# A change to a kernel

A Trainium2 kernel in raw Bass. Each change is traced through the code before it is run; then its result is given, and at the end why.

## The inputs

From the reference program:

~~~python
kernel_name = 'mk_metaformer_d2_conv_nhwc128_r2_1d9582'
~~~

The reference program's inputs, by name, type and shape:

~~~text
x: float32 [1, 128, 128, 64]
L0_conv_mask: float32 [1, 128, 128]
L0_conv_gamma: float32 [64]
L0_conv_beta: float32 [64]
L0_conv_Wq: float32 [64, 128]
L0_conv_Wk: float32 [64, 128]
L0_conv_Wv: float32 [64, 128]
L0_conv_Wb: float32 [64, 4]
L0_conv_Wu: float32 [64, 128]
L0_conv_bu: float32 [128]
L0_conv_Wo: float32 [128, 64]
L0_conv_bo: float32 [64]
L0_ffn_W: float32 [64, 64]
L0_ffn_V: float32 [64, 64]
L0_ffn_gamma: float32 [64]
L0_ffn_beta: float32 [64]
L1_conv_in_w: float32 [256, 64]
L1_conv_conv_w: float32 [128, 4]
L1_conv_conv_b: float32 [128]
L1_conv_x_w: float32 [36, 128]
L1_conv_dt_w: float32 [128, 4]
L1_conv_dt_b: float32 [128]
L1_conv_A_log: float32 [128, 16]
L1_conv_D: float32 [128]
L1_conv_out_w: float32 [64, 128]
L1_ffn_router_w: float32 [64, 8]
L1_ffn_router_b: float32 [8]
L1_ffn_expert_w: float32 [8, 64, 64]
L1_ffn_expert_b: float32 [8, 64]
~~~

## The kernel

This version passes the check below. Parts that the changes do not touch are left out, as marked.

~~~python
import numpy as np
from contextlib import ExitStack
import concourse.bass as bass
from concourse import mybir
F32 = mybir.dt.float32
BF16 = mybir.dt.bfloat16
I32 = mybir.dt.int32
ACT = mybir.ActivationFunctionType
ALU = mybir.AluOpType
AX = mybir.AxisListType
S = 128
Q = 128
D = 64
T = S * Q
GR = 4
GT = GR * Q
# ... lines 17 to 20 left out
def need(eng, sem, count):
    if not (isinstance(count, int) and count <= 0):
        eng.wait_ge(sem, count)
class Chain:
    def __init__(self, eng, sem):
        self.eng, self.sem, self.n = eng, sem, 0
# ... lines 27 to 30 left out
def rows_of_half(eng, dst, xT, g, landed):
    for a in range(2):
        eng.dma_start(dst.rearrange("d (p a q) -> d p a q", a=2, q=Q)[:, :, a, :],
# ... lines 34 to 39 left out
class Core:
    def __init__(self, nc, ctx):
        self.nc, self.used = nc, []
        def sb(name, shape, dt=F32):
            return ctx.enter_context(nc.sbuf_tensor(name, shape, dt))
        self.x = sb("x_tok", [Q, S, D])
        self.ident = sb("ident", [128, 128])
        self.one = sb("one_col", [128, 1])
    def sem(self, name):
        self.used.append(self.nc.alloc_semaphore(name=name))
        return self.used[-1]
# ... lines 51 to 54 left out
def identity_stage(nc, c):
    with ExitStack() as ctx:
        blank = c.sem("id_blank")
        made = c.sem("id_made")
        block = ctx.enter_context(nc.Block())
        @block.gpsimd
        def _(pool):
            nc.gpsimd.memset(c.ident[:, :], 0.0).then_inc(blank, 1)
            nc.gpsimd.memset(c.one[:, :], 1.0).then_inc(made, 1)
            pool.wait_ge(blank, 1)
            nc.gpsimd.affine_select(out=c.ident[:, :], in_=c.ident[:, :], compare_op=ALU.not_equal, fill=1.0,
# ... lines 66 to 74 stand in the diff
    GPC = 1 if paired else R // GR
    wide = 2 if twice else halves
    with ExitStack() as ctx:
        def sb(n, shape):
            return ctx.enter_context(nc.sbuf_tensor(name + n, shape, F32))
        cen = sb("_cen", [Q, RING, halves, R, D])
        out = sb("_out", [Q, RING, R // 2 if paired else R, 2, D])
        sq = sb("_sq", [Q, 2, CR, D])
        total, squares, std = sb("_sum", [Q, RING, CR]), sb("_squares", [Q, RING, CR]), sb("_std", [Q, RING, CR])
        add = sb("_add", [Q, 1])
        ps = ctx.enter_context(nc.psum_tensor(name + "_ps", [128, RING, GT], F32))
        sem = lambda n: c.sem(name + n)
        summed, centred, squared, spread, rooted, inverted, scaled, turned, taken, set_, more = (
            sem("_" + n) for n in ("summed", "centred", "squared", "spread", "rooted", "inverted", "scaled", "turned",
                                   "taken", "set", "more"))
        loaded = [sem("_loaded%d" % j) for j in range(RING)] if load is not None else None
        block = ctx.enter_context(nc.Block())
        rows = c.x[:, :, :].rearrange("q (a s) d -> q a s d", a=halves)
        part = lambda k: rows[:, :, bass.ds(k * R, R), :]
        each = lambda t: t.rearrange("q (a r b) -> q a r b", a=halves, b=1).to_broadcast([Q, halves, R, D])
        by_half = lambda t: t.rearrange("q (a r) -> q a r", a=halves)
        shaped = lambda t: t.rearrange("q (a r) d -> q a r d", a=halves)
        def run(eng, step, unrolled=False):
            def body(i, has):
                for j in range(RING):
                    step(i, i * RING + j, j, has(j))
            body(0, lambda j: lambda lag: lag <= j)
            body(1, lambda j: lambda lag: lag <= RING + j)
            if unrolled:
                for i in range(2, NCH // RING):
                    body(i, lambda j: lambda lag: True)
            else:
                with eng.Fori(2, NCH // RING) as i:
                    body(i, lambda j: lambda lag: True)
            for d in range(LAGS):
                step(None, NCH + d, d, lambda lag: LAGS >= lag > d)
        @block.sync
        def _(sp):
            if load is not None:
                source = load.rearrange("q (a s) d -> q a s d", a=halves)
                def piece(i, j):
                    need(sp, loaded[j], 16 * halves * i)
                    k = i * RING + j
                    for a in range(halves):
                        sp.dma_start(part(k)[:, a, :, :], source[:, a, bass.ds(k * R, R), :]).then_inc(loaded[j], 16)
# ... lines 120 to 124 left out
            if more_loads is not None:
                sp.wait_ge(more, more_loads(sp, more))
            if keep is not None:
                keep(sp, taken)
        @block.vector
        def _(dve):
            def step(i, k, j, has):
                if has(0):
                    if load is not None:
                        dve.wait_ge(loaded[j], 16 * halves * (i + 1))
                    need(dve, centred, k - RING + 1)
                    nc.vector.reduce_sum(by_half(total[:, j, :]), part(k), AX.X).then_inc(summed, 1)
                if has(2):
                    dve.wait_ge(rooted, k - 1)
                    need(dve, scaled, k - 2 - RING + 1)
                    nc.vector.reciprocal(std[:, (j - 2) % RING, :], std[:, (j - 2) % RING, :]).then_inc(inverted, 1)
                if has(0):
                    dve.wait_ge(summed, k + 1)
                    need(dve, scaled, k - RING + 1)
                    nc.vector.scalar_tensor_tensor(out=cen[:, j, :, :, :], in0=each(total[:, j, :]), scalar=-1.0 / D,
                                                   in1=part(k), op0=ALU.mult, op1=ALU.add).then_inc(centred, 1)
                if has(1):
# ... lines 147 to 153 stand in the diff
                if has(0):
                    act.wait_ge(centred, k + 1)
                    need(act, spread, k - 1)
                    nc.scalar.activation(shaped(sq[:, j % 2, :, :]), cen[:, j, :, :, :], ACT.Square).then_inc(squared, 1)
                if has(1):
                    b = (j - 1) % RING
                    act.wait_ge(spread, k)
                    need(act, scaled, k - RING)
                    nc.scalar.activation(std[:, b, :], squares[:, b, :], ACT.Sqrt, bias=add[:, :],
                                         scale=var_scale / D).then_inc(rooted, 1)
                if has(3):
                    for b in range(GPC):
                        g = (k - 3) * GPC + b
                        act.wait_ge(turned, g + 1)
                        slot = ((j - 3) * GPC + b) % RING
                        at = ((j - 3) * GPC + b) // RING
                        turn = g // RING if i is None else GPC * i + at
                        evacuate(*((g, ps[:, slot, :], slot, turn) if keep is not None else
                                   (g, ps[:, slot, :]))).then_inc(taken, 1)
            act.wait_ge(set_, 1)
            run(act, step)
        @block.gpsimd
        def _(pool):
            def step(i, k, j, has):
                if has(2):
                    b = (j - 2) % RING
                    pool.wait_ge(inverted, k - 1)
                    pool.wait_ge(squared, k - 1)
                    need(pool, turned, GPC * (k - 2 - RING + 1))
                    shape = [Q, R, wide, D]
                    rstd = std[:, b, :].rearrange("q (a r z) -> q r a z", a=halves, z=1).to_broadcast(shape)
                    src = cen[:, b, :, :, :].rearrange("q a r d -> q r a d")
                    dst = (out[:, b, :, 0:wide, :] if not paired else
                           out[:, b, :, :, :].rearrange("q p a d -> q (p a) d").rearrange("q r (z d) -> q r z d", z=1))
# ... lines 188 to 193 stand in the diff
                pool.wait_ge(set_, 1 + more_sets(set_))
        @block.tensor
        def _(pe):
            def step(i, k, j, has):
                if has(2):
                    slot = (j - 2) % RING
                    pe.wait_ge(scaled, k - 1)
                    for b in range(GPC):
                        need(pe, taken, (k - 2) * GPC + b - RING + 1)
                        bank = ps[:, ((j - 2) * GPC + b) % RING, :]
                        for r in range(GR):
                            block_in = out[:, slot, b * GR + r, :, :].rearrange("q a d -> q (a d)")
                            if plain:
                                ins = nc.tensor.matmul(bank[:, r * Q:(r + 1) * Q], lhsT=block_in, rhs=c.ident[:, :],
                                                       start=True, stop=True)
                            else:
                                ins = nc.tensor.transpose(bank[:, r * Q:(r + 1) * Q], block_in, c.ident[:, :])
                        ins.then_inc(turned, 1)
                if use is not None and has(4):
                    for b in range(GPC):
# ... lines 214 to 222 stand in the diff
                    nc.tensor.matmul(ps[:, 0, 0:Q], lhsT=c.ident[:, :], rhs=c.ident[:, :], start=True, stop=True)
def attention_stage(nc, c, A, x_in):
    with ExitStack() as ctx:
        def sb(name, shape, dt=F32):
            return ctx.enter_context(nc.sbuf_tensor(name, shape, dt))
        xT = sb("at_xT", [128, T // 2])
        xg = sb("at_xg", [128, 4, GT])
        wq, wk = sb("at_wq", [128, 128]), sb("at_wk", [128, 128])
        wvu = sb("at_wvu", [128, 256])
        wb = sb("at_wb", [128, 2 * HEADS])
# ... lines 233 to 239 left out
        def load_weights(sp, loaded):
            n = 0
            for dst, src in ((wq[0:D, :], A["Wq"]), (wk[0:D, :], A["Wk"]), (wvu[0:D, 0:128], A["Wv"]),
# ... lines 243 to 245 left out
                sp.dma_start(dst, src).then_inc(loaded, 16)
                n += 16
            return n
        def set_constants(done):
            nc.gpsimd.memset(ones[:, :], 1.0).then_inc(done, 1)
# ... lines 251 to 272 left out
        with ExitStack() as bctx:
            pairs = bctx.enter_context(nc.psum_tensor("at_pairs", [Q, S, HEADS], F32))
            paired = c.sem("at_paired")
            def evacuate(g, ps):
                return nc.scalar.activation(xT[:, bass.ds(g * GT, GT)], ps, ACT.Identity, bias=beta[:, :],
# ... lines 278 to 283 left out
            norm_stage(nc, c, "at_n", 1.0 + 1e-5, 1e-5 * 1e-6, evacuate, load=x_in, more_loads=load_weights,
                       more_sets=set_constants, use=pair)
            pb = bctx.enter_context(nc.sbuf_tensor("at_pb", [Q, HEADS, S], F32))
            psb = bctx.enter_context(nc.psum_tensor("at_psb", [128, HEADS, 128], F32))
            pst = bctx.enter_context(nc.psum_tensor("at_pst", [128, 512], F32))
            sem = lambda n: c.sem("ab_" + n)
            copied, masked, turned, mask_turned, done = (sem(n) for n in ("copied", "masked", "turned", "mask_turned", "done"))
            block = bctx.enter_context(nc.Block())
            @block.tensor
            def _(pe):
                nc.tensor.transpose(pst[:, 0:128], mask[:, :], c.ident[:, :])
                nc.tensor.matmul(pst[:, 128:128 + D], lhsT=ones[:, :], rhs=bo[:, :], start=True,
                                 stop=True).then_inc(mask_turned, 1)
                pe.wait_ge(copied, 1)
                for h in range(HEADS):
                    ins = nc.tensor.transpose(psb[:, h, :], pb[:, h, :], c.ident[:, :])
                ins.then_inc(turned, 1)
            @block.scalar
            def _(act):
                act.wait_ge(paired, S // 2)
                nc.scalar.copy(pb[:, :, :], pairs[:, :, :].rearrange("v q h -> v h q")).then_inc(copied, 1)
            @block.vector
            def _(dve):
                dve.wait_ge(mask_turned, 1)
                nc.vector.tensor_copy(maskT[:, :], pst[:, 0:128]).then_inc(done, 1)
                nc.vector.tensor_copy(bo_all[:, :], pst[:, 128:128 + D]).then_inc(done, 1)
                nc.vector.tensor_scalar(mask[:, :], mask[:, :], 1.0, NEG, ALU.subtract, ALU.mult).then_inc(masked, 1)
                nc.vector.tensor_scalar(wo[:, :], wo[:, :], 0.5, None, ALU.mult).then_inc(done, 1)
                dve.wait_ge(masked, 1)
                dve.wait_ge(turned, 1)
                for h in range(HEADS):
                    nc.vector.tensor_tensor(bias[:, h, :], psb[:, h, :], mask[:, :], ALU.add).then_inc(done, 1)
                dve.wait_ge(done, 3 + HEADS)
        attention_rows(nc, c, xT, xg, wq, wk, wvu, wo, bo_all, maskT, bias)
def row_steps(eng, step):
    def group(g, k, pair, has=lambda j: lambda lag: True):
        for j in range(GR):
            step(g * GR + j, j, g, k, has(j), pair)
# ... lines 322 to 330 left out
def attention_rows(nc, c, xT, xg, wq, wk, wvu, wo, bo_all, maskT, bias):
    with ExitStack() as ctx:
        def sb(name, shape, dt=F32):
            return ctx.enter_context(nc.sbuf_tensor(name, shape, dt))
# ... lines 335 to 343 left out
        ps_s = ctx.enter_context(nc.psum_tensor("ar_pss", [128, HEADS, 512], F32))
        ps_p = ctx.enter_context(nc.psum_tensor("ar_psp", [128, GT], F32))
        ps_v = ctx.enter_context(nc.psum_tensor("ar_psv", [128, 512], F32))
        ps_t = ctx.enter_context(nc.psum_tensor("ar_pst", [128, 512], F32))
        ps_o = ctx.enter_context(nc.psum_tensor("ar_pso", [128, 512], F32))
        p_s = ps_s[:, :, 0:128]
        o_T, p_y = ps_o[:, 0:128], ps_o[:, 128:128 + D]
        sem = lambda n: c.sem("ar_" + n)
# ... lines 352 to 358 left out
        block = ctx.enter_context(nc.Block())
# ... lines 360 to 363 left out
        def _(sp):
            def load(g, k):
                need(sp, v_made, GR * (g - 1))
                rows_of_half(sp, xg[0:D, k, :], xT, g, g_loaded[k])
            load(0, 0)
            load(1, 1)
            with sp.Fori(1, NG // 2) as i:
                g = 2 * i
                load(g, 0)
                load(g + 1, 1)
        @block.tensor
        def _(pe):
# ... lines 376 to 400 left out
            def turn(r, j):
                pe.wait_ge(evened, r + 1)
                need(pe, e_taken, r)
                for h in range(HEADS):
                    ins = nc.tensor.transpose(ps_t[:, tile(h)], ex[:, j, h, :], c.ident[:, :])
# ... lines 406 to 415 left out
            def step(r, j, g, k, has, pair):
                if has(0):
                    need(pe, added, r)
                    score(r, j, g, k)
                if has(4):
                    attend(r - 4, j, 1 - k)
                if has(3):
                    turn(r - 3, (j - 3) % GR)
                if has(0):
                    values(r, j, k)
                if pair is not None:
# ... lines 427 to 432 left out
                if has(5):
                    project_output(r - 5, (j - 5) % GR, has(4))
# ... lines 435 to 439 left out
        def _(dve):
# ... lines 441 to 467 left out
            def step(r, j, g, k, has, pair):
                if has(6):
                    add_to_x(r - 6)
                if has(0):
                    add_bias(r, j)
                if has(4):
                    apply_gate(r - 4, j, g - 1, 1 - k)
                if has(2):
                    invert_sums(r - 2, (j - 2) % GR)
                if has(0):
# ... lines 478 to 504 left out
        def _(act):
# ... lines 506 to 529 left out
            def step(r, j, g, k, has, pair):
                if has(1):
                    exponentiate(r - 1, (j - 1) % GR)
                if j == 0 and has(0) and not (isinstance(g, int) and g == 0):
                    take_u(g, k)
                if pair is not None and j == 2:
                    take_q(g + 1, 1 - k)
                if pair is not None and j == 3:
                    take_k(g + 1, 1 - k)
                if has(3):
                    take_turned(r - 3, (j - 3) % GR)
            take_q(0, 0)
# ... lines 542 to 547 stand in the diff
    TOL = 2.0 ** -21
    assert CH * L == T
    with ExitStack() as ctx:
        def sb(name, shape, dt=F32):
            return ctx.enter_context(nc.sbuf_tensor(name, shape, dt))
        n = sb("rn_n", [128, L, HALF])
        y = sb("rn_y", [128, L, HALF])
        def evacuate(g, ps):
            cs = Q // L * GR
            return nc.scalar.copy(n[:, :, bass.ds(g * cs, cs)].rearrange("p j c -> p c j"),
                                  ps.rearrange("p (c j) -> p c j", j=L))
        wd = sb("rn_wd", [128, 128])
        wT = sb("rn_wT", [128, 128])
        vd, vT = sb("rn_vd", [128, 128]), sb("rn_vT", [128, 128])
        join = sb("rn_join", [128, 128])
# ... lines 563 to 596 stand in the diff
                for m in (join, shift):
                    nc.gpsimd.memset(m[:, :], 0.0).then_inc(cleared, 1)
                pool.wait_ge(cleared, 2)
                for k, base in enumerate((0, -D, D)):
                    nc.gpsimd.affine_select(out=join[:, :], in_=join[:, :], compare_op=ALU.not_equal, fill=0.5,
                                            base=base, pattern=[[-1, 128]], channel_multiplier=1).then_inc(cleared, 1)
                    pool.wait_ge(cleared, 3 + k)
                nc.gpsimd.affine_select(out=shift[:, :], in_=shift[:, :], compare_op=ALU.not_equal, fill=1.0,
                                        base=D, pattern=[[-1, 128]], channel_multiplier=1).then_inc(cleared, 1)
# ... lines 606 to 619 stand in the diff
                pe.wait_ge(steps, 5)
                nc.tensor.matmul(pj[:, 1:2], lhsT=join[:, :], rhs=mc[:, 2:3], start=True, stop=True).then_inc(joined, 1)
                pe.wait_ge(steps, 7)
                nc.tensor.transpose(pt[:, 0:128], wd[:, :], c.ident[:, :]).then_inc(turned, 1)
# ... lines 624 to 636 stand in the diff
                chain(nc.vector.tensor_tensor(mc[:, 1:2], mv[:, 0:1], mc[:, 0:1], ALU.subtract))
                chain(nc.vector.tensor_tensor(mc[:, 1:2], mc[:, 1:2], mc[:, 1:2], ALU.mult))
                chain(nc.vector.tensor_tensor(mc[:, 2:3], mc[:, 1:2], mv[:, 1:2], ALU.add))
                dve.wait_ge(joined, 2)
                nc.vector.tensor_scalar(mc[:, 3:4], pj[:, 1:2], 1e-5, None, ALU.add).then_inc(var_ready, 1)
                dve.wait_ge(std_ready, 1)
                chain(nc.vector.reciprocal(a[:, :], mc[:, 2:3]))
# ... lines 644 to 650 stand in the diff
                act.wait_ge(var_ready, 1)
# ... lines 652 to 664 stand in the diff
            sem = lambda s: c.sem("rs_" + s)
            shifted, started, compared, worst_turned, flagged = (
                sem(s) for s in ("shifted", "started", "compared", "turned", "flagged"))
            summed, stepped = ([sem("%s%d" % (s, v)) for v in range(2)] for s in ("summed", "stepped"))
            more_summed, more_stepped, more_shifted, more_started = (
                sem(s) for s in ("more_summed", "more_stepped", "more_shifted", "more_started"))
            block = sctx.enter_context(nc.Block())
            UN = 4
            def drive(pe, slot, j, first=False):
                return nc.tensor.matmul(pu[:, slot, 0:HALF], lhsT=wT[:, :], rhs=at(n, j), start=True, stop=first)
            strand = [slice(0, HALF // 2), slice(HALF // 2, HALF)]
# ... lines 676 to 680 left out
            def _(pe):
                def step(t, slot, before, summed, stepped):
                    if t is not None:
                        pe.wait_ge(stepped, t)
                    nc.tensor.matmul(pu[:, slot, 0:HALF], lhsT=vT[:, :], rhs=before, start=False,
                                     stop=True).then_inc(summed, 1)
                def drive_strand(t, v, first=False):
                    return nc.tensor.matmul(strand_bank(t, v), lhsT=wT[:, :], rhs=n[:, t % L, strand[v]], start=True,
                                            stop=first)
                def add_strand(t, v, before):
                    nc.tensor.matmul(strand_bank(t, v), lhsT=vT[:, :], rhs=before, start=False,
# ... lines 692 to 713 left out
                for way in range(2):
                    for pair in range(2):
                        nc.tensor.transpose(pw[:, 0, (2 * way + pair) * 128:(2 * way + pair + 1) * 128],
                                            tp[:, way, pair, :, :].rearrange("p a d -> p (a d)"), c.ident[:, :])
                nc.tensor.transpose(pw[0:D, 1, ZC], later.inz[:, :], c.ident[:, :])
                nc.tensor.transpose(pw[:, 1, OC], later.ow[:, :], c.ident[0:D, 0:D])
                nc.tensor.transpose(pw[:, 1, XC], later.xw[:, :], c.ident[0:RANK + BCW, 0:RANK + BCW])
                nc.tensor.matmul(pw[:, 1, TC_], lhsT=later.xw[0:RANK, :], rhs=later.dtw[:, :], start=True,
                                 stop=True).then_inc(later_turned, 1)
                pe.wait_ge(compared, 2)
                nc.tensor.transpose(pf[0:1, 0:128], worst[:, :], c.ident[:, :]).then_inc(worst_turned, 1)
# ... lines 725 to 743 left out
            def _(pool):
                nc.gpsimd.memset(later.sel[:, :], 0.0).then_inc(cleared, 1)
                nc.gpsimd.memset(later.zero[:, :], 0.0).then_inc(cleared, 1)
                pool.wait_ge(cleared, 2)
                for part, at in enumerate((0, STATES, 2 * STATES)):
                    nc.gpsimd.affine_select(out=later.sel[:, :], in_=later.sel[:, :], compare_op=ALU.not_equal,
                                            fill=1.0, base=-at, pattern=[[-1, STATES]],
                                            channel_multiplier=1).then_inc(cleared, 1)
                    pool.wait_ge(cleared, 3 + part)
# ... lines 753 to 772 left out
            def _(dve):
# ... lines 774 to 778 left out
                for way in range(2):
                    for pair in range(2):
                        for half in range(2):
                            tap = order[way][pair][half]
                            nc.vector.tensor_scalar(tp[:, way, pair, half, :], later.inx[:, :], later.cw[:, tap:tap + 1],
# ... lines 784 to 794 left out
                nc.vector.reduce_max(worst1[:, :], pf[0:1, 0:128], AX.X).then_inc(compared, 1)
# ... lines 796 to 802 left out
        with ExitStack() as octx:
            DEEP = 4
            ring = octx.enter_context(nc.sbuf_tensor("rn_ring", [128, DEEP, GR, Q], F32))
            ps = octx.enter_context(nc.psum_tensor("rn_pso", [128, DEEP, GR, 2, D], F32))
            sem = lambda s: c.sem("ro_" + s)
            copied, turned, added = sem("copied"), sem("turned"), sem("added")
# ... lines 809 to 812 left out
            def _(act):
                def group(g, k):
                    need(act, turned, g - DEEP + 1)
                    nc.scalar.copy(ring[:, k, :, :].rearrange("p b (c j) -> p (b c) j", j=L),
                                   y[:, :, bass.ds(g * cs, cs)].rearrange("p j c -> p c j")).then_inc(copied, 1)
# ... lines 818 to 823 left out
            def _(pe):
                def group(g, k):
                    pe.wait_ge(copied, g + 1)
                    need(pe, added, 2 * (g - DEEP + 1))
                    for j in range(GR):
                        ins = nc.tensor.transpose(ps[:, k, j, :, :].rearrange("p a d -> p (a d)"),
                                                  ring[:, k, j, :], c.ident[:, :])
                    ins.then_inc(turned, 1)
# ... lines 832 to 837 left out
            def _(dve):
                dve.wait_ge(later_turned, 1)
                for way in range(2):
                    for pair in range(2):
                        nc.vector.tensor_copy(later.taps[:, way, pair, :],
                                              pw[:, 0, (2 * way + pair) * 128:(2 * way + pair + 1) * 128]
                                              ).then_inc(later_copied, 1)
                nc.vector.tensor_copy(later.z[:, :], pw[0:D, 1, ZC]).then_inc(later_copied, 1)
                nc.vector.tensor_copy(later.out[:, :], pw[:, 1, OC]).then_inc(later_copied, 1)
                nc.vector.tensor_copy(later.bc[:, :], pw[:, 1, INNER + D + RANK:INNER + D + RANK + BCW]).then_inc(later_copied, 1)
                nc.vector.tensor_copy(later.dt[:, :], pw[:, 1, TC_]).then_inc(later_copied, 1)
                nc.vector.tensor_scalar(later.dg[:, :], c.ident[:, :], later.dd[:, :], None, ALU.mult).then_inc(later_copied, 1)
                with dve.Fori(0, groups // DEEP) as i:
                    for k in range(DEEP):
                        g = DEEP * i + k
                        dve.wait_ge(turned, g + 1)
                        for half in range(2):
                            rows = c.x[:, bass.ds(g * GR + half * (S // 2), GR), :]
                            nc.vector.tensor_tensor(rows, rows, ps[:, k, :, half, :], ALU.add).then_inc(added, 1)
                dve.wait_ge(added, 2 * groups)
                dve.wait_ge(later_copied, 9)
INNER, STATES, RANK, TAPS = 128, 16, 4, 4
TC = 1024
HALF = TC // 2
RING = 4
# ... lines 863 to 868 left out
NC = T // TC
PAD = 4
BCW = 2 * STATES
FLAT = STATES * TC // 128
BLOCKS = TC // Q
class ScanWeights:
    def __init__(self, nc, ctx, W):
        def sb(name, shape):
            return ctx.enter_context(nc.sbuf_tensor(name, shape, F32))
        self.nc, self.W = nc, W
        self.inx, self.inz = sb("sw_inx", [INNER, D]), sb("sw_inz", [INNER, D])
        self.cw, self.xw = sb("sw_cw", [INNER, TAPS]), sb("sw_xw", [RANK + BCW, INNER])
        self.dtw, self.al, self.ow = sb("sw_dtw", [RANK, INNER]), sb("sw_al", [INNER, STATES]), sb("sw_ow", [D, INNER])
        self.cb, self.db, self.dd = sb("ss_cb", [INNER, 1]), sb("ss_db", [INNER, 1]), sb("ss_D", [INNER, 1])
        self.taps, self.z = sb("ss_taps", [128, 2, 2, INNER]), sb("ss_wz", [D, INNER])
        self.bc, self.dt = sb("ss_wbc", [INNER, BCW]), sb("ss_wdt", [INNER, INNER])
        self.out, self.dg, self.A = sb("ss_wout", [INNER, D]), sb("ss_dg", [INNER, INNER]), sb("ss_A", [INNER, STATES])
        self.sel = ctx.enter_context(nc.sbuf_tensor("ss_sel", [128, STATES], BF16))
        self.zero = sb("ss_zero", [D, PAD + 1])
    def load(self, sp, loaded):
        W, n = self.W, 0
        with self.nc.allow_non_contiguous_dma(reason="512 weights"):
            for dst, src in ((self.inx[:, :], W["in_w"][0:INNER, :]), (self.inz[:, :], W["in_w"][INNER:2 * INNER, :]),
                             (self.cw[:, :], W["conv_w"]), (self.cb[:, :], col_of(W["conv_b"])),
                             (self.xw[:, :], W["x_w"]), (self.dtw[:, :], W["dt_w"].rearrange("d r -> r d")),
                             (self.db[:, :], col_of(W["dt_b"])), (self.al[:, :], W["A_log"]),
                             (self.dd[:, :], col_of(W["D"])), (self.ow[:, :], W["out_w"])):
                sp.dma_start(dst, src).then_inc(loaded, 16)
                n += 16
        return n
def state_space_stage(nc, c, w, y_scratch, rows, nd, split):
    with ExitStack() as ctx:
        def sb(name, shape, dt=F32):
            return ctx.enter_context(nc.sbuf_tensor(name, shape, dt))
# ... lines 903 to 912 left out
        with ExitStack() as nctx:
            SLOTS = 4
            turned_n = nctx.enter_context(nc.sbuf_tensor("ss_turned", [128, SLOTS, GT], F32))
            edged = c.sem("ss_edged")
            def evacuate(g, ps, slot, turn):
                need(nc.scalar, kept[slot], turn if isinstance(turn, int) and turn <= 0 else 32 * turn)
                return nc.scalar.copy(turned_n[:, slot, :], ps)
            def keep(sp, taken):
# ... lines 921 to 923 left out
                for g in range(NG // 2):
                    sp.wait_ge(taken, g + 1)
# ... lines 926 to 937 left out
            norm_stage(nc, c, "ss_n", 1.0, 1e-6, evacuate, keep=keep, wake=WAKE)
        state_scan(nc, c, load_chunk, ns, n_loaded, kept, k, y_scratch, rows, split)
class Way:
    def __init__(self, back, by_v, by_a, before):
        self.back, self.v, self.a, self.before = back, by_v, by_a, before
        self.start = before.start + NC if before is not None else 0
        self.d = tuple(sorted(by_v + by_a))
        self.g = tuple(s for s in range(STATES) if s not in self.d)
        self.decay_ring = 4 if len(self.d) % 4 == 0 else 5
    def of(self, n):
        return self.before if isinstance(n, int) and self.before is not None and n <= self.start else self
    def upto(self, units, n, each=1):
        w = self.of(n)
        per = len(units(w)) // each
        done = NC * (len(units(w.before)) // each) if w.before is not None else 0
        return n * per + (done - w.start * per)
    def past(self, units, n, s, ring):
# ... lines 955 to 957 left out
        w = self.before if isinstance(n, int) and n == self.start else self
        if w is None:
# ... lines 960 to 962 left out
def state_scan(nc, c, load_chunk, ns, n_loaded, n_kept, k, y_scratch, rows, split):
# ... lines 964 to 969 left out
    with ExitStack() as ctx:
        def sb(name, shape, dt=F32):
            return ctx.enter_context(nc.sbuf_tensor("s_" + name, shape, dt))
        def sem(name):
            return c.sem("s_" + name)
# ... lines 975 to 990 left out
        bank = lambda name: ctx.enter_context(nc.psum_tensor("s_" + name, [128, TC], F32))
        p_u = [bank("pu0"), bank("pu1")]
        p_y, p_p = bank("py"), bank("pp")
        b_made, v_injected, g_injected, v_decayed, g_decayed, scanned, kept, read, summed, half_summed = (
            sem(s) for s in ("b_made", "v_inj", "g_inj", "v_dec", "g_dec", "scanned", "kept", "read", "summed",
# ... lines 996 to 1010 left out
        block = ctx.enter_context(nc.Block())
        halves = [slice(0, HALF), slice(HALF, TC)]
# ... lines 1013 to 1018 left out
        def run(eng, unit, prepare=lambda w: (), tail=lambda w: (), own=lambda w: (), begin=()):
            def chunk(w, n, par, first=False, last=False):
                before = w.before if first else w
                nxt = w if not last else backward if w is forward else None
                for s in range(U):
                    unit(w, n, par, s, before, nxt)
                    if nxt is not None:
                        for at, step in prepare(nxt):
                            if at == s:
                                step(nxt, n + 1, 1 - par)
                    if before is not None:
                        for at, step in tail(before):
                            if at == s:
                                step(before, n - 1, 1 - par)
                    for at, step in own(w):
                        if at == s:
                            step(w, n, par)
            for step in begin:
                step(forward, 0, 0)
            for w in (forward, backward):
                chunk(w, w.start, 0, first=True)
                chunk(w, w.start + 1, 1)
                with eng.Fori(1, NC // 2 - 1) as i:
                    chunk(w, 2 * i + w.start, 0)
                    chunk(w, 2 * i + (w.start + 1), 1)
                chunk(w, w.start + NC - 2, 0)
                chunk(w, w.start + NC - 1, 1, last=True)
        @block.tensor
        def _(pe):
            def bc_taken(w, m):
                pe.wait_ge(*((bt_taken, m + 1) if w is forward else (r_copied, m + 1)))
# ... lines 1050 to 1060 left out
            def convolve(hf):
                def step(w, m, par):
                    pe.wait_ge(n_loaded[par], 16 * (m + 2 - par))
                    if w is forward or (isinstance(m, int) and m == NC):
# ... lines 1065 to 1102 left out
            def turn_x(w, m, par):
# ... lines 1104 to 1107 left out
                for j in range(BLOCKS):
                    ins = nc.tensor.transpose(p_p[:, j * Q:(j + 1) * Q], dtx[:, par, j * Q:(j + 1) * Q], c.ident[:, :])
                ins.then_inc(x_turned, 1)
            def turn_in(w, n, par, s):
# ... lines 1112 to 1114 left out
                for j in range(BLOCKS):
                    ins = nc.tensor.transpose(p_u[s % 2][:, j * Q:(j + 1) * Q], sT[:, r % TURN_RING, j, :], c.ident[:, :])
                ins.then_inc(turned_in, 1)
            def spread_b(w, n, par, s):
# ... lines 1119 to 1121 left out
                for hf in halves:
# ... lines 1123 to 1126 left out
            def total(w, n, par, s):
                if s == 0 and w.of(n) is forward:
# ... lines 1129 to 1131 left out
                pe.wait_ge(read, n * U + s + 1)
                for hf in halves:
                    ins = nc.tensor.matmul(p_y[:, hf], lhsT=c.ident[:, :], rhs=hc[:, s % RING, hf],
# ... lines 1135 to 1142 left out
            def add_forward(hf):
                def step(w, n, par):
                    pe.wait_ge(y_loaded, 16 * (n - NC + 1))
                    ins = nc.tensor.matmul(p_y[:, hf], lhsT=c.ident[:, :], rhs=yf[:, hf], start=False, stop=False)
# ... lines 1147 to 1159 left out
            def unit(w, n, par, s, before, nxt):
                if before is None and s == 0 and s in w.v:
                    spread_b(w, 0, 0, 0)
                mw, m, mpar, ms = after(w, n, par, s + 1, nxt)
                if mw is not None and ms in mw.v:
                    spread_b(mw, m, mpar, ms)
                if mw is not None and ms in mw.a:
# ... lines 1167 to 1169 left out
                elif before is not None:
                    total(before, n - 1, 1 - par, s - LAG_SUM + U)
            a, b = halves
# ... lines 1173 to 1180 left out
            run(pe, unit, prepare.get, tail.get, own.get,
# ... lines 1182 to 1186 left out
        def _(act):
# ... lines 1188 to 1272 left out
            def keep(w, n, s):
# ... lines 1274 to 1276 left out
            def take_y(w, m, par):
                need(act, y_stored, 16 * m)
                act.wait_ge(half_summed, m + 1)
                nc.scalar.copy(yo[:, halves[0]], p_y[:, halves[0]]).then_inc(y_taken, 1)
                act.wait_ge(summed, U * (m + 1))
                nc.scalar.copy(yo[:, halves[1]], p_y[:, halves[1]]).then_inc(y_taken, 1)
# ... lines 1283 to 1313 left out
        def _(pool):
# ... lines 1315 to 1335 left out
            def read_c(n, s):
# ... lines 1337 to 1339 left out
                nc.gpsimd.tensor_tensor(hc[:, s % RING, :], h[:, s % RING, :], cc[:, s % C_RING, :],
                                        ALU.mult).then_inc(read, 1)
# ... lines 1342 to 1423 left out
        def _(sp):
# ... lines 1425 to 1432 left out
            def spread_row(dst, m, row, spread):
                src = rows[m // NC][m % NC, row, :].rearrange("(a t) -> a t", a=1).to_broadcast([128, TC])
                sp.dma_start(dst, src).then_inc(spread, 16)
# ... lines 1436 to 1447 left out
            def load_flat(m):
                sp.wait_ge(r_stored, 16 * (m + 1))
                need(sp, remained, m)
                src = rows[m // NC][m % NC, 0:STATES, :].rearrange("r (b t) -> (r b) t", t=FLAT)
                sp.dma_start(flat[:, :], src).then_inc(f_loaded, 16)
# ... lines 1453 to 1495 left out
EXPERTS = 8
def experts_stage(nc, c, W, out):
    SLOTS = 4
    with ExitStack() as ctx:
        def sb(name, shape, dt=F32):
            return ctx.enter_context(nc.sbuf_tensor(name, shape, dt))
# ... lines 1502 to 1507 left out
        def load_weights(sp, loaded):
            sp.dma_start(we[0:D, :, :], W["expert_w"].rearrange("e d c -> d e c")).then_inc(loaded, 16)
            return 16
        def set_ones(done):
            nc.gpsimd.memset(we[D:128, :, :], 0.0).then_inc(done, 1)
# ... lines 1513 to 1517 left out
        def evacuate(g, ps):
# ... lines 1519 to 1546 left out
        norm_stage(nc, c, "ex_n", 1.0, 1e-5, evacuate, more_loads=load_weights, more_sets=set_ones, before=router_there,
                   use=route, plain=True)
# ... lines 1549 to 1558 left out
        ps = ctx.enter_context(nc.psum_tensor("ee_ps", [Q, GR, EXPERTS, D], F32))
        sem = lambda n: c.sem("ee_" + n)
        ranked, steps, shifted, exped, biased, weighted = (sem(n) for n in ("ranked", "steps", "shifted", "exped", "biased",
                                                                           "weighted"))
        made, scaled, weighed, carried, halved, quartered, summed, stored = (
            sem(n) for n in ("made", "scaled", "weighed", "carried", "halved", "quartered", "summed", "stored"))
        loaded = [sem("loaded%d" % k) for k in range(SLOTS)]
# ... lines 1566 to 1570 left out
        def _(sp):
            sp.dma_start(we[D:D + 1, :, :], W["expert_b"].rearrange("(a e) c -> a e c", a=1)).then_inc(biased, 16)
            def load(g):
                need(sp, made, GR * (g - SLOTS + 1))
                rows_of_half(sp, xg[0:D, g % SLOTS, :], xT, g, loaded[g % SLOTS])
# ... lines 1576 to 1603 left out
        def _(pe):
            def group(g, k, i):
                pe.wait_ge(loaded[k], 32 * (i + 1))
                for j in range(GR):
                    need(pe, weighed, g * GR + j - GR + 1)
                    nc.tensor.matmul(ps[:, j, :, :], lhsT=xg[:, k, j * Q:(j + 1) * Q], rhs=we[:, :, :],
                                     start=True, stop=True).then_inc(made, 1)
# ... lines 1611 to 1618 left out
        def _(act):
# ... lines 1620 to 1622 left out
            for g in range(NG):
# ... lines 1624 to 1628 left out
                for j in range(GR):
                    r = g * GR + j
                    act.wait_ge(made, r + 1)
# ... lines 1632 to 1743 left out
def build(nc, I, out):
    with ExitStack() as ctx:
# ... lines 1746 to 1750 left out
        W = {n: I["L1_conv_" + n] for n in ("in_w", "conv_w", "conv_b", "x_w", "dt_w", "dt_b", "A_log", "D", "out_w")}
# ... lines 1752 to 1755 left out
        rows = [nc.dram_tensor("rows_scratch%d" % way, (T // TC, BCW, TC), F32, kind="Internal").ap() for way in range(2)]
# ... lines 1757 to 1784 left out
~~~

## The check

Each version is built for the chip and then run in the instruction-level simulator with its race detector on. The run must end, and the outputs must be finite and agree with the reference within bounds. A version can fail by a data race, a semaphore race, a deadlock, NaN or inf, wrong values, a read of memory that it has not written, or a refusal by the build. The simulator fills memory that was never written with NaN and refuses most reads of bytes that still belong to an earlier tile.

## Change 1, to the kernel above

~~~diff
--- before.py
+++ after.py
@@ -66,9 +66,9 @@
                                     base=0, pattern=[[-1, 128]], channel_multiplier=1).then_inc(made, 1)
             pool.wait_ge(made, 2)
 def norm_stage(nc, c, name, var_scale, var_add, evacuate, halves=1, twice=False, load=None, more_loads=None,
-               more_sets=None, before=None, use=None, keep=None, plain=False, wake=0):
+               more_sets=None, before=None, use=None, keep=None, plain=False, wake=0, stats=None):
     CR, RING = 8, 4
-    LAGS = 4 if use is not None else 3
+    LAGS = 5 if stats is not None else 4 if use is not None else 3
     R = CR // halves
     NCH = S // CR
     paired = use is not None or keep is not None
@@ -147,7 +147,12 @@
                     b = (j - 1) % RING
                     dve.wait_ge(squared, k)
                     nc.vector.reduce_sum(squares[:, b, :], sq[:, b % 2, :, :], AX.X).then_inc(spread, 1)
-            run(dve, step)
+                if stats is not None:
+                    if has(0) and k == 3:
+                        stats.take_weights(dve)
+                    if has(5):
+                        stats.read(dve, k - 5)
+            run(dve, step, stats is not None)
         @block.scalar
         def _(act):
             def step(i, k, j, has):
@@ -188,6 +193,8 @@
                     nc.gpsimd.tensor_tensor(dst, src.to_broadcast(shape) if twice else src, rstd,
                                             ALU.mult).then_inc(scaled, 1)
             nc.gpsimd.memset(add[:, :], var_add).then_inc(set_, 1)
+            if stats is not None:
+                stats.clear()
             run(pool, step)
             if more_sets is not None:
                 pool.wait_ge(scaled, NCH)
@@ -214,9 +221,14 @@
                         g = (k - 4) * GPC + b
                         pe.wait_ge(taken, g + 1)
                         use(g)
+                if stats is not None and has(4):
+                    pe.wait_ge(taken, k - 3)
+                    stats.product(pe, k - 4)
             if before is not None:
                 before()
-            run(pe, step, use is not None)
+            if stats is not None:
+                stats.turn_weights(pe)
+            run(pe, step, use is not None or stats is not None)
             if wake:
                 pe.wait_ge(taken, NCH - 3)
                 for _ in range(wake):
@@ -542,6 +554,37 @@
             take_k(0, 0)
             take_u(0, 0)
             row_steps(act, step)
+class RowStatistics:
+    def __init__(self, nc, ctx, c, n, wd, vd, wT, vT, st):
+        self.nc, self.c, self.n, self.wd, self.vd, self.wT, self.vT, self.st = nc, c, n, wd, vd, wT, vT, st
+        self.ps = ctx.enter_context(nc.psum_tensor("rn_psw", [128, 2, 512], F32))
+        self.pt = ctx.enter_context(nc.psum_tensor("rn_pst", [128, 512], F32))
+        self.loaded, self.cleared, self.turned, self.copied, self.made, self.stats_read = (
+            c.sem("rw_" + s) for s in ("loaded", "cleared", "turned", "copied", "made", "read"))
+    def clear(self):
+        for m in (self.wd, self.vd):
+            self.nc.gpsimd.memset(m[0:D, D:2 * D], 0.0).then_inc(self.cleared, 1)
+            self.nc.gpsimd.memset(m[D:2 * D, 0:D], 0.0).then_inc(self.cleared, 1)
+    def turn_weights(self, pe):
+        pe.wait_ge(self.loaded, 128)
+        pe.wait_ge(self.cleared, 4)
+        self.nc.tensor.transpose(self.pt[:, 0:128], self.wd[:, :], self.c.ident[:, :])
+        self.nc.tensor.transpose(self.pt[:, 128:256], self.vd[:, :], self.c.ident[:, :]).then_inc(self.turned, 1)
+    def take_weights(self, dve):
+        dve.wait_ge(self.turned, 1)
+        self.nc.vector.tensor_copy(self.wT[:, :], self.pt[:, 0:128]).then_inc(self.copied, 1)
+        self.nc.vector.tensor_copy(self.vT[:, :], self.pt[:, 128:256]).then_inc(self.copied, 1)
+    def product(self, pe, k):
+        if k == 0:
+            pe.wait_ge(self.copied, 2)
+        need(pe, self.stats_read, k - 1)
+        self.nc.tensor.matmul(self.ps[:, k % 2, :], lhsT=self.wT[:, :], rhs=self.n[:, :, k * 16:(k + 1) * 16],
+                              start=True, stop=True).then_inc(self.made, 1)
+    def read(self, dve, k):
+        dve.wait_ge(self.made, k + 1)
+        self.nc.vector.bn_stats(self.st[:, k, :], self.ps[:, k % 2, :]).then_inc(self.stats_read, 1)
+        if k == 15:
+            dve.wait_ge(self.stats_read, 16)
 def recurrence_stage(nc, c, W, V, gamma, beta, later):
     CH, L, HEAD = 512, 32, 16
     HALF = CH // 2
@@ -563,34 +606,26 @@
         shift = sb("rn_shift", [128, 128])
         gm, bt = sb("rn_gamma", [128, 1]), sb("rn_beta", [128, 1])
         a, cc = sb("rn_a", [128, 1]), sb("rn_c", [128, 1])
+        st = sb("rn_st", [128, 16, 6])
+        stats = RowStatistics(nc, ctx, c, n, wd, vd, wT, vT, st)
         def load_weights(sp, loaded):
-            k = 0
             for half in (slice(0, D), slice(D, 2 * D)):
                 for dst, src in ((wd[half, half], W), (vd[half, half], V), (gm[half, :], col_of(gamma)),
                                  (bt[half, :], col_of(beta))):
-                    sp.dma_start(dst, src).then_inc(loaded, 16)
-                    k += 16
-            return k + later.load(sp, loaded)
-        def clear_corners(done):
-            for m in (wd, vd):
-                nc.gpsimd.memset(m[0:D, D:2 * D], 0.0).then_inc(done, 1)
-                nc.gpsimd.memset(m[D:2 * D, 0:D], 0.0).then_inc(done, 1)
-            return 4
-        norm_stage(nc, c, "rn_n", 1.0, 1e-5, evacuate, halves=2, more_loads=load_weights, more_sets=clear_corners)
+                    sp.dma_start(dst, src).then_inc(stats.loaded, 16)
+            return later.load(sp, loaded)
+        norm_stage(nc, c, "rn_n", 1.0, 1e-5, evacuate, halves=2, more_loads=load_weights, stats=stats)
         y0 = sb("rn_y0", [128, HALF])
         yh = sb("rn_yh", [128, HEAD, HALF])
         flag = sb("rn_flag", [1, 1], I32)
         with ExitStack() as bctx:
-            st = bctx.enter_context(nc.sbuf_tensor("rn_st", [128, 16, 6], F32))
             mv = bctx.enter_context(nc.sbuf_tensor("rn_mv", [128, 2], F32))
             mc = bctx.enter_context(nc.sbuf_tensor("rn_mc", [128, 4], F32))
-            ps = bctx.enter_context(nc.psum_tensor("rn_psw", [128, 2, 512], F32))
             pj = bctx.enter_context(nc.psum_tensor("rn_psj", [128, 512], F32))
-            pt = bctx.enter_context(nc.psum_tensor("rn_pst", [128, 512], F32))
+            pt = stats.pt
             sem = lambda s: c.sem("rb_" + s)
-            cleared, turned, copied, made, read, joined, steps, var_ready, std_ready = (
-                sem(s) for s in ("cleared", "turned", "copied", "made", "read", "joined", "steps",
-                                 "var", "std"))
+            cleared, turned, joined, steps, var_ready, std_ready = (
+                sem(s) for s in ("cleared", "turned", "joined", "steps", "var", "std"))
             block = bctx.enter_context(nc.Block())
             @block.gpsimd
             def _(pool):
@@ -606,14 +641,6 @@
                 pool.wait_ge(cleared, 6)
             @block.tensor
             def _(pe):
-                nc.tensor.transpose(pt[:, 0:128], wd[:, :], c.ident[:, :])
-                nc.tensor.transpose(pt[:, 128:256], vd[:, :], c.ident[:, :]).then_inc(turned, 1)
-                pe.wait_ge(copied, 2)
-                nf = n[:, :, :].rearrange("p j c -> p (j c)")
-                for k in range(16):
-                    need(pe, read, k - 1)
-                    nc.tensor.matmul(ps[:, k % 2, :], lhsT=wT[:, :], rhs=nf[:, k * 512:(k + 1) * 512],
-                                     start=True, stop=True).then_inc(made, 1)
                 pe.wait_ge(steps, 1)
                 pe.wait_ge(cleared, 6)
                 nc.tensor.matmul(pj[:, 0:1], lhsT=join[:, :], rhs=mv[:, 0:1], start=True, stop=True).then_inc(joined, 1)
@@ -624,13 +651,6 @@
             @block.vector
             def _(dve):
                 chain = Chain(dve, steps)
-                dve.wait_ge(turned, 1)
-                nc.vector.tensor_copy(wT[:, :], pt[:, 0:128]).then_inc(copied, 1)
-                nc.vector.tensor_copy(vT[:, :], pt[:, 128:256]).then_inc(copied, 1)
-                for k in range(16):
-                    dve.wait_ge(made, k + 1)
-                    nc.vector.bn_stats(st[:, k, :], ps[:, k % 2, :]).then_inc(read, 1)
-                dve.wait_ge(read, 16)
                 chain(nc.vector.bn_aggr(mv[:, :], st[:, :, :].rearrange("p k s -> p (k s)")))
                 dve.wait_ge(joined, 1)
                 chain(nc.vector.tensor_copy(mc[:, 0:1], pj[:, 0:1]))
@@ -644,7 +664,7 @@
                 chain(nc.vector.tensor_scalar(wd[:, :], wd[:, :], a[:, :], gm[:, :], ALU.mult, ALU.mult))
                 chain(nc.vector.tensor_scalar(cc[:, :], mc[:, 0:1], a[:, :], gm[:, :], ALU.mult, ALU.mult))
                 chain(nc.vector.tensor_tensor(cc[:, :], bt[:, :], cc[:, :], ALU.subtract))
-                dve.wait_ge(turned, 2)
+                dve.wait_ge(turned, 1)
                 chain(nc.vector.tensor_copy(wT[:, :], pt[:, 0:128]))
             @block.scalar
             def _(act):
@@ -652,13 +672,13 @@
                 nc.scalar.activation(mc[:, 2:3], mc[:, 3:4], ACT.Sqrt).then_inc(std_ready, 1)
                 act.wait_ge(std_ready, 1)
         tp = sb("sw_tp", [INNER, 2, 2, 2, D])
-        pw = ctx.enter_context(nc.psum_tensor("sw_ps", [128, 2, 512], F32))
+        pw = stats.ps
         cleared, scaled, later_turned, later_copied = (c.sem("sw_" + n) for n in ("cleared", "scaled", "turned", "copied"))
         ZC, OC, XC, TC_ = (slice(at, at + size) for at, size in ((0, INNER), (INNER, D), (INNER + D, RANK + BCW), (256, INNER)))
         with ExitStack() as sctx:
             pu = sctx.enter_context(nc.psum_tensor("rn_psu", [128, 4, 512], F32))
             pe_end = sctx.enter_context(nc.psum_tensor("rn_pse", [128, 512], F32))
-            pf = sctx.enter_context(nc.psum_tensor("rn_psf", [128, 512], F32))
+            pf = stats.pt
             diff = sctx.enter_context(nc.sbuf_tensor("rn_diff", [128, HALF], F32))
             worst = sctx.enter_context(nc.sbuf_tensor("rn_worst", [128, 1], F32))
             worst1 = sctx.enter_context(nc.sbuf_tensor("rn_worst1", [1, 1], F32))
~~~

### Trace

1. The hunks, in order.
- `norm_stage` gains `stats=None`; `LAGS` becomes 5 when it is set, so the tail runs `d` = 0..4.
- Vector `step`: `take_weights` at `k == 3`, `stats.read(dve, k - 5)` at lag 5; the loop is unrolled.
- Pool: `stats.clear()` before `run(pool, step)`.
- Tensor: `turn_weights` before the loop, `product(pe, k - 4)` at lag 4 behind `taken >= k - 3`; unrolled.
- New class `RowStatistics`: PSUM `rn_psw` [128, 2, 512] and `rn_pst` [128, 512], six `rw_` semaphores.
- `recurrence_stage`: `st` moves out; eight loads increment `stats.loaded`; `clear_corners` goes; `pt = stats.pt`.
- Later block: transposes, matmuls, copies and `bn_stats` are removed with their waits; `turned` 2 becomes 1.
- `pw = stats.ps`, `pf = stats.pt`.

2. Shapes for `rn_n`. `halves=2`, CR = 8, R = 4, NCH = 16, `paired` is false, GPC = 1. `evacuate` has cs = 128 // 32 * 4 = 16, so group g writes `n[:, :, 16g:16g+16]`. `product` k reads `n[:, :, k*16:(k+1)*16]`, 32 × 16 = 512 elements, exactly group k. The output `ps[:, k % 2, :]` is 512 fp32, one bank. The two free dims step inside the partition row. `bn_stats` sees another grouping of the same 8192 columns in 16 equal groups, so the aggregate is unchanged up to rounding.

3. PSUM banks. During the norm stage: `rn_psw` 2, `rn_pst` 1, `rn_n_ps` [128, 4, 512] 4, total 7. Next block: 3 + `pj` 1 = 4. Scan block: 3 + `pu` 4 + `pe_end` 1 = 8; before it was 2 + 4 + 1 + 1 = 8. Output block: 3 + `rn_pso` 4 × 4 × 2 × 64 fp32 = 4 banks, total 7. All fit in 8. SBUF: `st` is 384 bytes, alive longer; small growth.

4. The tail with LAGS = 5. `has(lag)` is `5 >= lag > d`, k = 16 + d, j = d.
- Scalar and Pool: lags 1, 2 and 3 run for d < lag as before; d = 3, 4 emit nothing. j = 4 is never used as a slot.
- Tensor lag 4: main loop k = 4..15 gives products 0..11, tail d = 0..3 gives 12..15. The last waits `taken >= 16`, which the 16 evacuations reach.
- Vector lag 5: `body(0)` has lag ≤ 3; `body(1)` has 5 ≤ 4 + j for j ≥ 1, so k = 5 reads 0. k = 15 reads 10; tail d = 0..4 reads 11..15.
Every index is covered once, and k is a Python integer on both unrolled engines.

5. Does `n` arrive before the product? Product m waits `taken >= m + 1`. `taken` is incremented only by the Scalar copies, on a queue the Trainium skill (PSUM — Partial Sum Buffer) calls strict FIFO, so count m + 1 is group m. `pe.wait_ge(taken, k - 3)` closes it.

6. The two-bank ring. Product m writes bank m % 2 after `need(pe, self.stats_read, k - 1)`: m = 2 waits 1 (read 0, bank 0); m = 9 waits 8 (read 7, bank 1); m = 15 waits 14 (read 13, bank 1). Read m waits `made >= m + 1`. Product m + 1 may overlap read m, in the other bank. Each matmul has `start=True`. No collision arises.

7. Can the new waits form a cycle? Vector step k waits for product k − 5, issued in Tensor step k − 1. That step needs `scaled >= k - 2` (Pool step k − 1, needing `inverted >= k - 2` from Vector step k − 1, issued earlier), `taken >= k - 4` (Scalar step k − 2, needing `centred` and `spread` from Vector step k − 2 and `turned` from Tensor step k − 3), and `stats_read >= k - 6` (Vector step k − 2). All point backwards. At the start, Tensor waits for `loaded` 128 and `cleared` 4, which depend on SP and the head of the Pool queue only; Vector k = 3 waits `turned` 1, and Tensor k = 4 waits `copied` 2 from it. No loop closes.

8. Weight loads and corners. Two halves × four DMAs × 16 = 128, and the wait is for the full 128. `load` is None, so SP issues these first. `later.load` returns 160 on `more`, which SP awaits in full. The four memsets write the off-diagonal corners, the DMAs the diagonal blocks: disjoint bytes. `set_` gets only the `add` memset, and `act.wait_ge(set_, 1)` matches it; the `more_sets` branch is skipped. In the passing version the same memsets were guarded the same way by a count. `gm` and `bt` are read by Vector in the next block; their DMAs were awaited by Tensor at 128, which reaches Vector through `turned`.

9. Bank `pt`. Both transposes write it, the increment is on the second, and matmuls complete in program order per the Trainium skill (TensorE: Matmul & The Clock Gate). Both copies run on Vector after `turned >= 1`. `wT` is read by product 0 after `copied >= 2`. Later, `transpose(pt[:, 0:128], wd ...)` follows `steps >= 7`, long after those copies. `turned` in that block now has one increment, and the wait is 1.

10. Waits that left with the removed blocks. `dve.wait_ge(read, 16)` before `bn_aggr` is replaced by `dve.wait_ge(self.stats_read, 16)` in read 15. Vector overwrites `wd` and later `wT`: the transposes of `wd` and all 16 products precede `made` 16, which Vector awaited in read 15. `vT` is complete at `copied` 2, awaited by Tensor, its later reader. Tensor's first instruction in the block now waits `steps` 1 and `cleared` 6.

11. Was any old end-of-stage wait lost? `pool.wait_ge(scaled, NCH)` and the `set_` wait went with `more_sets`. The last Pool multiply is awaited by Tensor at k = 17 (`scaled >= 16`), and the last evacuation by `taken >= 16`. The state-space call already runs without `more_sets`; the deciding point here is that each final increment has a waiter.

12. Reused banks. `pw` is the same tensor as the product ring. Tensor overwrites it in the scan block; the last reader, `bn_stats` 15, finished before `bn_aggr`, whose `steps` increments Tensor awaited. Each region Vector copies from `pw` is first written by a transpose or a `start=True` matmul, and read behind `later_turned`. `pf[0:1, 0:128]` overwrites `pt` after `compared >= 2`. The final `wT` copy from `pt` is a `chain` call in the previous block; the body of `Chain` and the Vector lines producing `compared` are left out. Tensor's `drive_strand` already reads that `wT` in the passing version, so that order exists before the transpose into `pf`.

13. Weighing. Banks peak at 8, lags cover all 16 groups, counts match, and no cycle appears. The riskiest new access is product m overwriting bank m % 2 while `bn_stats` reads it, closed by `need(pe, self.stats_read, k - 1)`; the read of `n` is closed by `pe.wait_ge(taken, k - 3)`. The remaining doubt is the builder's acceptance of the strided `rhs` and the unseen lines. The version is expected to pass.

Verdict before the run: it passes the check (chance of passing: 85 in 100).

### Result

The version failed with a data race.

~~~text
RaceCondition: Serialization hazard (Pool instruction with Q7 core 4 writing SBUF partitions 64-79 then Pool instruction with Q7 core 0 writing SBUF partitions 64-79): the earlier instruction is Pool instruction #419 and engine Pool is only synchronized with Pool instructions through #418 when the current instruction issues; two Q7 cores both reading, or both writing, the same 16 SBUF partitions at the same time can corrupt data and hang the Pool engine (seen on trn2 hardware). Make the Pool engine wait for the earlier instruction's completion before it issues the current one.
Earlier instruction:
I-2952 :  PL Memset out=[dt.float32@rn_n_add_set:[[1, 128], [1, 1]]] mode=Const constant=925353388  update:S[rn_n_set]++1
Current instruction:
I-2954 :  PL Memset out=[dt.float32@rn_wd_set+8192:[[128, 64], [1, 64]]] mode=Const constant=0  update:S[rw_cleared]++1
~~~

## Trying a fix

The earlier instruction, #419, is the 128-partition memset of `add`, where core 4 writes partitions 64-79. The current one is `m[D:2 * D, 0:D]` for `wd`: offset 8192 is 64 rows of 128, so core 0, counted from the operand's start, writes the same partitions. The change puts `stats.clear()` directly behind the `add` memset, with no Pool wait. The removed path had `pool.wait_ge(scaled, NCH)` before the corners and `1 + more_sets(set_)` after them. A repair needs both sides. After the corners, the first 128-partition multiply again puts core 4 where core 0 wrote `vd`; its `inverted` and `squared` waits do not cover `cleared`. Among the four corner memsets, cores 0-3 keep one mapping for each partition half, so none needs a wait between them.

~~~diff
--- before.py
+++ after.py
@@ -195,5 +195,7 @@
             nc.gpsimd.memset(add[:, :], var_add).then_inc(set_, 1)
             if stats is not None:
+                pool.wait_ge(set_, 1)
                 stats.clear()
+                pool.wait_ge(stats.cleared, 4)
             run(pool, step)
             if more_sets is not None:
~~~

`set_` at 1 completes the `add` memset before any corner starts, and `cleared` at 4 completes all four corners before the first multiply. Both counts come from earlier Pool instructions, so no cycle arises, and Scalar and Tensor keep their own waits on the same values. No space is added. The remaining risk is a second fault behind the first, in the reused banks or in left-out lines; the printed orders there look complete. Chance of passing: 88 in 100.

The patched version passed the check.

The run confirms that the two waits together end the reported hazard and that the check finds no second fault behind it; the patched version was not run on a chip. No run tested either wait alone, so the need for `pool.wait_ge(stats.cleared, 4)` rests on the code. The patch cures the fault. It gives up the overlap of the corner memsets with their Pool neighbours and keeps the whole change.

## Why change 1 failed

The deciding rule comes from the message: two Q7 cores must not both read, or both write, the same 16 partitions at once. Here both write. The bytes here are disjoint, and that does not help. The Trainium skill (GPSIMD Engine Reference) confirms that consecutive Pool instructions are no barrier between cores. Before the change, waits in the Pool queue itself separated the corner memsets from their neighbours. The message reports corruption and hangs seen on trn2.

The trace in hindsight. Step 8 reached the memsets and closed on bytes and on the old code: "disjoint bytes" and "In the passing version the same memsets were guarded the same way by a count." The second sentence is false. Before, Pool itself waited ahead of them and after them. In the failing version only Tensor waits for them, on `cleared`, which does not order them against the Pool instructions next to them.

Step 11 noted that `pool.wait_ge(scaled, NCH)` and the `set_` wait "went with `more_sets`", but asked whether each final increment has a waiter, not what those waits separated.

No step looked at the Pool neighbours of `stats.clear()`. Step 13 named the product ring in PSUM as the riskiest new access and left the Pool queue out of its doubts. The counts of banks, lags and semaphores in steps 2 to 7 hold on recount.

To carry over. When Pool instructions are moved to another place in the Pool queue, or a wait between them is removed, compare their start partitions with those of the Pool instructions before and after them. Where two both read, or both write, the same partitions from different starts, even in different tensors, check that before the later one Pool waits for the earlier one's completion, on its semaphore, on one that is raised only after it completes, or by an explicit drain.
